# A change to a kernel

A Trainium2 kernel in raw Bass. Each change is traced through the code before it is run; then its result is given, and at the end why.

## The inputs

From the reference program:

~~~python
kernel_name = 'mk_gnn_resnorm_d2_gnn_r32_e8f6f0'
~~~

The reference program's inputs, by name, type and shape:

~~~text
x: float32 [512, 256]
src: int32 [16384]
dst: int32 [16384]
edge_attr_512: float32 [16384, 512]
L0_gnn_m0_w: float32 [512, 256]
L0_gnn_m0_b: float32 [256]
L0_gnn_m1_w: float32 [256, 256]
L0_gnn_m1_b: float32 [256]
L0_gnn_m2_w: float32 [256, 256]
L0_gnn_m2_b: float32 [256]
L0_gnn_d0_w: float32 [256, 1024]
L0_gnn_d0_b: float32 [1024]
L0_gnn_d1_w: float32 [1024, 1024]
L0_gnn_d1_b: float32 [1024]
L0_gnn_d2_w: float32 [1024, 256]
L0_gnn_d2_b: float32 [256]
L0_gnn_ln1_g: float32 [256]
L0_gnn_ln1_b: float32 [256]
L0_gnn_ln2_g: float32 [256]
L0_gnn_ln2_b: float32 [256]
L1_gnn_Wq: float32 [256, 256]
L1_gnn_Wk: float32 [256, 256]
L1_gnn_Wv: float32 [256, 256]
L1_gnn_O_w: float32 [256, 256]
L1_gnn_O_b: float32 [256]
L1_gnn_ln1_w: float32 [256]
L1_gnn_ln1_b: float32 [256]
L1_gnn_f1_w: float32 [256, 512]
L1_gnn_f1_b: float32 [512]
L1_gnn_f2_w: float32 [512, 256]
L1_gnn_f2_b: float32 [256]
L1_gnn_ln2_w: float32 [256]
L1_gnn_ln2_b: float32 [256]
L1_gnn_gru_w_ih: float32 [256, 768]
L1_gnn_gru_w_hh: float32 [256, 768]
L1_gnn_gru_b_ih: float32 [768]
L1_gnn_gru_b_hh: float32 [768]
~~~

## The kernel

This version passes the check below. Parts that the changes do not touch are left out, as marked.

~~~python
from contextlib import ExitStack
import concourse.bass as bass
from concourse import mybir
F32 = mybir.dt.float32
F32R = mybir.dt.float32r
BF16 = mybir.dt.bfloat16
FP16 = mybir.dt.float16
I32 = mybir.dt.int32
ALU = mybir.AluOpType
ACT = mybir.ActivationFunctionType
AX_X = mybir.AxisListType.X
P = 128
N = 512
H = 256
E = 16384
EIN = 512
D = 1024
HEADS = 8
DH = H // HEADS
BLK = 512
TB = BLK // P
NBLK = E // BLK
KE = EIN // P
KH = H // P
KD = D // P
NC = N // P
LN_EPS = 1e-5
PACK_BITS = 12
DIRECT = (NBLK - 2, NBLK - 1)
SORT_BLOCKS = (4,) * 6 + (3,) * 2
SORTS = len(SORT_BLOCKS)
SORT_FIRST = tuple(sum(SORT_BLOCKS[:s]) for s in range(SORTS))
COLS_SORT = max(SORT_BLOCKS) * TB
TILES = COLS_SORT + NC - 1
CHUNK = 5
SORT_TILES = tuple(n * TB + NC - 1 for n in SORT_BLOCKS)
CHUNKS = [(s, c, min(CHUNK, SORT_TILES[s] - c * CHUNK)) for s in range(SORTS) for c in range(-(-SORT_TILES[s] // CHUNK))]
NQ = len(CHUNKS)
PADS = NC - 1
D1_FIRST = KD - 6
HOTS_AT = NBLK - 12
COUNT_AFTER = (6, 13, 20, 26)
COUNTS = len(COUNT_AFTER) + 1
ROW = H + 3
COLS = {}
# ... lines 46 to 50 left out
NCOLS = _at
ROWS = {}
# ... lines 53 to 58 left out
NROWS = _at
def gnn_kernel(nc, x_rows_d, edges_d, src_d, dst_d, w0_d, w1_d, w2_d, m2b_d, cols_d, rows_d, d0_d, d1_d, d2_d,
               wqk_d, wv_d, wo_d, f1_d, f2_d, wih_d, whh_d, out_d):
    ctx = ExitStack()
    with ctx:
        mem = [ctx]
        def sb(name, shape, dt=F32):
            return mem[0].enter_context(nc.sbuf_tensor(name, shape, dt))
        def sem(name):
            return ctx.enter_context(nc.semaphore(name))
        x_rows = sb("x_rows", [P, NC, H])
# ... lines 70 to 138 left out
        iota = sb("iota", [P, N], FP16)
        no_edge = sb("no_edge", [P, ROW])
        edge_id = sb("edge_id", [P, E // P, ROW - H])
        no_weight = sb("no_weight", [P, P], FP16)
# ... lines 143 to 146 left out
        def flat(x, par):
            return x[:, par].rearrange("p k e -> p (k e)")
        HALF_X = KE * BLK // 2
# ... lines 150 to 157 left out
        res = sb("res", [P, NC, H])
# ... lines 159 to 174 left out
        d1_hi = sb("d1_hi", [P, KD, N], F32R)
# ... lines 176 to 208 left out
        second_mem.close()
        node_mem.close()
        mem[0] = ctx
        ps = ctx.enter_context(nc.psum_tensor("ps", [P, 8, 512], F32))
        SUM, CNT = 4, 6
        group_sum = ps[:, SUM:SUM + 2].rearrange("p b (h f) -> p (b h) f", h=2)
        group_cnt = ps[:, CNT:CNT + 2].rearrange("p b (h n) -> p (b h) n", h=2)
        sorted_d = nc.dram_tensor("sorted_rows", (SORTS * TILES * P, ROW), F32, kind="Internal").ap()
        SCORE_BANK, OUT_BANK = (2, 6, 2), (3, 1, 0)
        D0_BANK = (4, 6, 7, 5)
        GRU_BANKS = (0, 4, 6, 0)
        NODE_HALF = (range(0, NC // 2), range(NC // 2, NC))
        NH = N // 2
        HALF = (slice(0, NH), slice(NH, N))
        def col(name, i):
            at, _ = COLS[name]
            return cols[:, at + i:at + i + 1]
        def span(name):
            at, size = ROWS[name]
            return at, at + size
        def row(name, lo=0, n=None):
            at, size = ROWS[name]
            return rows[:, at + lo:at + lo + (n or size)]
        def product_rows(c):
            return ps[:, 4 + c, 0:H]
        def sum_rows(c):
            return group_sum[:, c]
        def turned_bank(half, k):
            return ps[:, 2 + half, k * NH:(k + 1) * NH]
        def row_half(r):
            return r.rearrange("p (a f) -> p a f", a=1).to_broadcast([P, NC // 2, H])
        def bias_row(i):
            return bias_sum[:, i]
        def row_all(name):
            return row(name).rearrange("p (a f) -> p a f", a=1).to_broadcast([P, NC, H])
# ... lines 244 to 257 left out
        gelu0, gelu1, gelu2 = sem("gelu0"), sem("gelu1"), sem("gelu2")
        gelu0_hi, gelu1_hi = sem("gelu0_hi"), sem("gelu1_hi")
        lo0_done, lo1_done = sem("lo0_done"), sem("lo1_done")
        m2_biased, ids_in = sem("m2_biased"), sem("ids_in")
        padded = [sem(f"padded{s}") for s in range(SORTS)]
        scattered = [sem("scattered0"), sem("scattered1")]
        reloaded = [sem("reloaded0"), sem("reloaded1")]
        sorted_hi_done, sorted_ready, sorted_summed = sem("sorted_hi_done"), sem("sorted_ready"), sem("sorted_summed")
        direct_split, direct_hot_done, direct_summed = sem("direct_split"), sem("direct_hot_done"), sem("direct_summed")
        count_out, count_step = sem("count_out"), sem("count_step")
        hat_ready, hat_turned, act_ready = sem("hat_ready"), sem("hat_turned"), sem("act_ready")
        skip_ready = sem("skip_ready")
        d0_done, d1_done, d2_done = sem("d0_done"), sem("d1_done"), sem("d2_done")
        gelu_out, gelu_split = sem("gelu_out"), sem("gelu_split")
        d1w_hi_done, d1w_split = sem("d1w_hi_done"), sem("d1w_split")
        d2w_hi_done, d2w_split = sem("d2w_hi_done"), sem("d2w_split")
        qkv_done, qkv_out = sem("qkv_done"), sem("qkv_out")
        scores_ready, exp_done = sem("scores_ready"), sem("exp_done")
        prod_ready, prod_summed = sem("prod_ready"), sem("prod_summed")
# ... lines 277 to 285 left out
        dve_step = sem("dve_step")
        var_ready, rstd_ready, halves = sem("var_ready"), sem("rstd_ready"), sem("halves")
        W = [slice(g * KH * H, (g + 1) * KH * H) for g in range(4)]
        K_HALF = (slice(0, KE // 2), slice(KE // 2, KE))
        block = ctx.enter_context(nc.Block())
        def wait(eng, s, value):
            if not isinstance(value, int) or value > 0:
                eng.wait_ge(s, value)
        LAG_PREP, LAG_SUM = 5, 6
        FIRST_PADS = 3
        COUNTS_OUT_AT = tuple(q + LAG_SUM + 1 for q in COUNT_AFTER[:-1])
        def bank_x(b):
            return 2 + b % 2
        def bank_y(b):
            return 3 - b % 2
        def last_of_sort(q):
            return q + 1 == NQ or CHUNKS[q + 1][0] != CHUNKS[q][0]
        def place_of(b, t):
            sort = max(s for s in range(SORTS) if SORT_FIRST[s] <= b)
            return sort * COLS_SORT + (b - SORT_FIRST[sort]) * TB + t
        @block.sync
        def _(sp):
            def load_x(b):
                wait(sp, x_lo_done, 2 * (b - 1))
                sp.dma_start(x_raw[:, b % 2].rearrange("p k e -> p (k e)"), edges_d[b]).then_inc(x_loaded[b % 2], 16)
            def reload(q):
                sort, c, n = CHUNKS[q]
                if c == 0:
                    past = SORT_FIRST[sort] + SORT_BLOCKS[sort]
                    for par in range(2):
                        sp.wait_ge(scattered[par], 64 * ((past + 1 - par) // 2))
                    sp.wait_ge(padded[sort], 16 * PADS)
                if q >= 2:
                    sp.wait_ge(sorted_ready, q - 1)
                at = (sort * TILES + CHUNK * c) * P
                sp.dma_start(sorted_raw[:, q % 2, 0:n], sorted_d[at:at + n * P].rearrange("(t p) f -> p t f", p=P)
                             ).then_inc(reloaded[q % 2], 16)
# ... lines 323 to 330 left out
            for b in range(NBLK):
                if b + 3 < NBLK:
                    load_x(b + 3)
                if b == NBLK - 6:
                    sp.dma_start(x_rows[:].rearrange("p c f -> p (c f)"), x_rows_d).then_inc(early_loaded, 16)
                    sp.dma_start(d0_w[:].rearrange("p a b -> p (a b)"), d0_d).then_inc(early_loaded, 16)
                    for s in range(SORTS):
# ... lines 338 to 341 left out
            for q in range(NBLK - LAG_PREP + 1, NQ):
                reload(q)
            sp.wait_ge(direct_summed, len(DIRECT))
            sp.dma_start(d1_w[:, D1_FIRST:].rearrange("p a b -> p (a b)"), d1_d[:, D1_FIRST * D:]).then_inc(d1_loaded, 16)
            for dst, src in ((w_ih, wih_d), (w_hh, whh_d)):
                sp.dma_start(dst[:].rearrange("p a b -> p (a b)"), src).then_inc(gru_loaded, 16)
            sp.wait_ge(d0_done, 2 * KD)
            sp.dma_start(d2_w, d2_d.rearrange("p (a b) -> p a b", b=H)).then_inc(d2_loaded, 16)
            sp.wait_ge(count_step, 1 + 4 * COUNTS)
            sp.dma_start(rows[:], rows_d.to_broadcast([P, NROWS])).then_inc(rows_loaded, 16)
            sp.wait_ge(d1_done, KD)
# ... lines 353 to 358 left out
        SECOND = 16 * 5
        @block.gpsimd
        def _(pool):
# ... lines 362 to 374 left out
            pool.iota(pad_no[:], [[0, 1], [0, SORTS], [P, PADS]], base=0, channel_multiplier=1,
                      allow_small_or_imprecise_dtypes=True)
            pool.iota(pad_row[:], [[TILES * P, SORTS], [P, PADS]], base=0, channel_multiplier=1,
                      allow_small_or_imprecise_dtypes=True)
            pool.iota(tile_no[:], [[0, SORTS], [CHUNK, TB], [1, CHUNK]], base=0, channel_multiplier=0,
                      allow_small_or_imprecise_dtypes=True).then_inc(consts, 1)
            pool.memset(count[:], 0.0).then_inc(count_step, 1)
            for b in range(DIRECT[0]):
                if b >= 2:
                    pool.wait_ge(scattered[b % 2], 64 * (b // 2))
                if b == 0:
                    pool.wait_ge(placed, 1)
                pool.tensor_copy(m2[:, b % 2, :, H:ROW], edge_id[:, b * TB:(b + 1) * TB]).then_inc(ids_in, 1)
                if b == FIRST_PADS:
                    pool.wait_ge(pads_placed, 1)
# ... lines 390 to 393 left out
                pool.wait_ge(ids_in, b + 1)
                for t in range(TB):
                    pool.wait_ge(gelu2, 2 * b + t // 2 + 1)
                    at = place_of(b, t)
                    pool.indirect_dma_start(out=sorted_d, out_offset=bass.IndirectOffsetOnAxis(ap=place[:, at:at + 1], axis=0),
                                            in_=m2[:, b % 2, t], in_offset=None).then_inc(scattered[b % 2], 16)
            pool.drain()
            norms = [0]
            def inverse_std(chunks):
                norms[0] += 1
                cs = slice(chunks[0], chunks[-1] + 1)
                pool.wait_ge(var_ready, norms[0])
                pool.tensor_tensor(rstd[:, cs], var_eps[:, cs], minus_half[:, cs], ALU.pow).then_inc(rstd_ready, 1)
            pool.wait_ge(direct_summed, len(DIRECT))
            pool.memset(minus_half, -0.5).then_inc(halves, 1)
            pool.wait_ge(halves, 1)
            inverse_std(NODE_HALF[0])
            inverse_std(NODE_HALF[1])
            pool.wait_ge(rows_loaded, 16)
            for i, (norm_bias, bias) in enumerate((("ln1_b", "d2_b"), ("t_ln1_b", "f2_b"))):
                pool.tensor_tensor(bias_sum[:, i], row(norm_bias), row(bias), ALU.add).then_inc(bias_sums, 2)
            for half in range(2):
                inverse_std(NODE_HALF[half])
                inverse_std(NODE_HALF[half])
            for _ in ("o", "f2"):
                for half in range(2):
                    inverse_std(NODE_HALF[half])
            for c in range(NC):
                inverse_std([c])
        @block.scalar
        def _(act):
# ... lines 425 to 428 left out
            def round_x(b):
                for h in range(2):
                    if h == 0:
                        act.wait_ge(x_loaded[b % 2], 16 * ((b + 1) // 2))
                        wait(act, l0_done, 2 * (b - 1))
                    nc.scalar.activation(x_hi[:, b % 2, K_HALF[h]], x_raw[:, b % 2, K_HALF[h]],
                                         ACT.Copy).then_inc(x_hi_done, 1)
            def gelu(done, out_hi, bank, bias, rest_done, rests, hi_signal, signal, b, m):
                act.wait_ge(done, 2 * b + m + 1)
                nc.scalar.activation(out_hi[:, m], ps[:, bank], ACT.Gelu, bias=col(bias, m)).then_inc(hi_signal, 1)
                wait(act, rest_done, rests)
                nc.scalar.activation(m_out[:, m], ps[:, bank], ACT.Gelu, bias=col(bias, m)).then_inc(signal, 1)
            def gelu_0(b, m):
                gelu(l0_done, m0_hi, (1, bank_x(b - 1))[m], "m0_b", lo1_done, 2 * (b - 1) + m + 1, gelu0_hi, gelu0, b, m)
            def gelu_1(b, m):
                gelu(l1_done, m1_hi, (0, bank_x(b))[m], "m1_b", lo0_done, 2 * b + m + 1, gelu1_hi, gelu1, b, m)
            def gelu_2(b, h):
                act.wait_ge(m2_biased, 2 * b + h + 1)
                if h == 0:
                    wait(act, scattered[b % 2], 64 * (b // 2))
                two = slice(2 * h, 2 * h + 2)
                rows_in = m2_in[:, h].rearrange("p (t f) -> p t f", t=2)
                last = nc.scalar.activation(m2[:, b % 2, two, 0:H], rows_in, ACT.Gelu)
                if b in DIRECT:
                    i = DIRECT.index(b)
                    act.wait_ge(x_lo_done, 2 * DIRECT[0] + 2)
                    act.wait_ge(l0_done, 2 * b + 2)
                    last = nc.scalar.activation(direct_hi[i][:, two], rows_in, ACT.Gelu)
                last.then_inc(gelu2, 1)
            def round_sorted(q):
                _, _, n = CHUNKS[q]
                act.wait_ge(reloaded[q % 2], 16 * (q // 2 + 1))
                wait(act, sorted_summed, q - 1)
                nc.scalar.activation(sorted_hi[:, q % 2, 0:n], sorted_raw[:, q % 2, 0:n, 0:H],
                                     ACT.Copy).then_inc(sorted_hi_done, 1)
            def counts_out(s):
                if s < COUNTS - 2:
                    act.wait_ge(sorted_summed, COUNT_AFTER[s] + 1)
                else:
                    act.wait_ge(direct_summed, s - COUNTS + 3)
                if s < COUNTS - 1:
                    wait(act, count_step, 1 + 4 * s)
                into = packed if s < COUNTS - 1 else packed_last
                for r in range(2):
                    nc.scalar.activation(into[:, r], ps[:, CNT + r], ACT.Copy).then_inc(count_out, 1)
            for g, ws in enumerate(W):
                act.wait_ge(w_loaded[g], 16)
# ... lines 476 to 484 left out
            for b in range(NBLK - 1):
                if b in COUNTS_OUT_AT:
                    counts_out(COUNTS_OUT_AT.index(b))
                gelu_1(b, 0)
                gelu_1(b, 1)
# ... lines 490 to 497 left out
            round_sorted(NQ - 4)
            gelu_1(NBLK - 1, 0)
            gelu_1(NBLK - 1, 1)
            round_sorted(NQ - 3)
            round_sorted(NQ - 2)
            counts_out(COUNTS - 2)
            gelu_2(NBLK - 1, 0)
            round_sorted(NQ - 1)
            gelu_2(NBLK - 1, 1)
            counts_out(COUNTS - 1)
            turned = [0]
            def affine(half, scale, bias):
                turned[0] += 1
                act.wait_ge(hat_turned, turned[0])
                for k in range(KH):
                    out, src = act_T[:, k, HALF[half]], turned_bank(half, k)
                    if scale:
                        nc.scalar.activation(out, src, ACT.Identity, bias=col(bias, k),
                                             scale=col(scale, k)).then_inc(act_ready, 1)
                    else:
                        nc.scalar.activation(out, src, ACT.Copy).then_inc(act_ready, 1)
            def round_d1w(m):
                if m >= 2:
                    act.wait_ge(d1_done, m - 1)
                nc.scalar.activation(d1w_hi[:, m % 2], d1_w[:, :, m * P:(m + 1) * P], ACT.Copy).then_inc(d1w_hi_done, 1)
            def gelu_split_out(i, out, bias, hi):
                if i >= 4:
                    act.wait_ge(gelu_split, i - 3)
                nc.scalar.activation(d_T[:, i % 4, 0:hi.shape[-1]], out, ACT.Gelu, bias=bias)
                nc.scalar.activation(hi, out, ACT.Gelu, bias=bias).then_inc(gelu_out, 1)
            act.wait_ge(early_loaded, 48)
            affine(0, "ln1_g", "ln1_b")
            for i in range(2 * KD):
                half, m = divmod(i, KD)
                if i == 2:
                    affine(1, "ln1_g", "ln1_b")
                if i in (8, 11):
                    act.wait_ge(d1_loaded, 16)
                    round_d1w(i // 11)
                act.wait_ge(d0_done, i + 1)
                gelu_split_out(i, ps[:, D0_BANK[m % 4], 0:NH], col("d0_b", m), d0_hi[:, m, HALF[half]])
            for m in range(KD):
                act.wait_ge(d1_done, m + 1)
                gelu_split_out(2 * KD + m, ps[:, m % 4], col("d1_b", m), d1_hi[:, m])
                if m + 2 < KD:
                    round_d1w(m + 2)
                if m in (3, 4):
                    act.wait_ge(d2_loaded, 16)
                    ks = slice((m - 3) * 4, (m - 3) * 4 + 4)
                    nc.scalar.activation(d2w_hi[:, ks], d2_w[:, ks], ACT.Copy).then_inc(d2w_hi_done, 1)
            act.wait_ge(bias_sums, 5)
            for out, at in ((b_hi_lo[0:33, 0:3 * H], span("b_ih")), (b_hi_lo[0:33, 3 * H:], (span("b_hh")[0] + 2 * H, span("b_hh")[1]))):
                nc.scalar.activation(out, rows[0:33, slice(*at)], ACT.Copy).then_inc(b_hi_done, 1)
            def qkv(c):
                act.wait_ge(qkv_done, c + 1)
                nc.scalar.activation(qk_rows[:, c], ps[:, c % 2], ACT.Copy).then_inc(qkv_out, 1)
                nc.scalar.activation(v_rows[:, c], ps[:, 4 + c % 2, 0:H], ACT.Copy).then_inc(qkv_out, 1)
# ... lines 555 to 559 left out
            def exponential(c, at):
                act.wait_ge(scores_ready, at)
                nc.scalar.activation(probs[:, c], probs[:, c], ACT.Exp, scale=float(DH) ** -0.5).then_inc(exp_done, 1)
            def sums_out(c, at):
                act.wait_ge(prod_summed, at)
                nc.scalar.activation(x1[:, c], ps[:, OUT_BANK[c], 0:H], ACT.Copy).then_inc(x1_out, 1)
# ... lines 566 to 583 left out
            for half in range(2):
                affine(half, "t_ln1_w", "t_ln1_b")
                for pair in range(2):
                    act.wait_ge(f1_done, 2 * half + pair + 1)
                    for m in (2 * pair, 2 * pair + 1):
                        nc.scalar.activation(f1_T[:, m, HALF[half]], ps[:, pair, (m % 2) * NH:(m % 2 + 1) * NH], ACT.Relu,
                                             bias=col("f1_b", m)).then_inc(f1_relu, 1)
            affine(0, "t_ln2_w", "t_ln2_b")
            for c in range(NC):
# ... lines 593 to 601 left out
        def _(dve):
            def rest_x(b, h):
                dve.wait_ge(x_hi_done, 2 * b + h + 1)
                ks = K_HALF[h]
                nc.vector.tensor_tensor(x_lo[:, b % 2, ks], x_raw[:, b % 2, ks], x_hi[:, b % 2, ks].bitcast(F32),
                                        ALU.subtract).then_inc(x_lo_done, 1)
            def rest_w(g):
                dve.wait_ge(w_hi_done, g + 1)
                nc.vector.tensor_tensor(w_lo[:, W[g]], w_raw[:, W[g]], w_hi[:, W[g]].bitcast(F32),
                                        ALU.subtract).then_inc(w_split, 1)
            idx_steps = [0]
            def idx(ins):
                idx_steps[0] += 1
                ins.then_inc(idx_step, 1)
            def idx_wait():
                dve.wait_ge(idx_step, idx_steps[0])
            GROUP, LOCAL, FAR, NEAR = range(4)
# ... lines 619 to 660 left out
            def group_tiles():
                one = slice(0, 1)
                for g in (1, 2, 3):
                    at = group_at[one, g].rearrange("p (s a b) -> p s a b", a=1, b=1).to_broadcast([1, SORTS, TB, CHUNK])
                    idx(nc.vector.tensor_tensor(tile_past[one, g - 1], tile_no[one], at, ALU.is_ge))
                idx_wait()
                idx(nc.vector.tensor_tensor(tile_past[one, 0], tile_past[one, 0], tile_past[one, 1], ALU.add))
                idx_wait()
                idx(nc.vector.tensor_tensor(tile_group[one], tile_past[one, 0], tile_past[one, 2], ALU.add))
            def place_edges():
                ranks = ps[:, CNT + 1].rearrange("p (g s c) -> p g s c", g=NC, s=SORTS)
                first = group_row[:].rearrange("p g (s a) -> p g s a", a=1).to_broadcast([P, NC, SORTS, COLS_SORT])
                idx(nc.vector.tensor_tensor(rank[:], ranks, first, ALU.add))
                idx_wait()
                idx(nc.vector.tensor_tensor(rank[:], rank[:], group_hot[:, :, :, COLS_SORT - 1:], ALU.mult))
                idx_wait()
                idx(nc.vector.tensor_reduce(place_f[:], rank[:].rearrange("p g s c -> p (s c) g"), AX_X, ALU.add))
                idx_wait()
                nc.vector.tensor_copy(place[:], place_f[:]).then_inc(placed, 1)
# ... lines 680 to 700 left out
            def rest(hi, lo, signal, done, b, m):
                dve.wait_ge(signal, 2 * b + m + 1)
                nc.vector.tensor_tensor(lo[:, m], m_out[:, m], hi[:, m].bitcast(F32), ALU.subtract).then_inc(done, 1)
            def rest_0(b, m):
                rest(m0_hi, m0_lo, gelu0, lo0_done, b, m)
            def rest_1(b, m):
                rest(m1_hi, m1_lo, gelu1, lo1_done, b, m)
            def biased(b, h):
                dve.wait_ge(l2_done, 2 * b + h + 1)
                wait(dve, gelu2, 2 * b + h - 1)
                two = [P, 2, H]
                nc.vector.tensor_tensor(m2_in[:, h].rearrange("p (t f) -> p t f", t=2),
                                        ps[:, (bank_y(b), 0)[h]].rearrange("p (t f) -> p t f", t=2),
                                        m2b[:].rearrange("p (a f) -> p a f", a=1).to_broadcast(two), ALU.add).then_inc(m2_biased, 1)
            def hot_src(q):
                _, _, n = CHUNKS[q]
                dve.wait_ge(reloaded[q % 2], 16 * (q // 2 + 1))
                wait(dve, sorted_summed, q - 1)
                every = iota[:, 0:P].rearrange("p (a n) -> p a n", a=1).to_broadcast([P, n, P])
                local = sorted_raw[:, q % 2, 0:n, H:H + 1].to_broadcast([P, n, P])
                nc.vector.tensor_tensor(src_hot[:, q % 2, 0:n], every, local, ALU.is_equal)
            def hot_dst(q, t):
                _, _, n = CHUNKS[q]
                if t < n:
                    near, unit = (sorted_raw[:, q % 2, t, H + i:H + i + 1] for i in (1, 2))
                    nc.vector.tensor_scalar(pack_hot[:, q % 2, t], iota[:, 0:2 * P], near, unit, ALU.is_equal, ALU.mult)
            def rest_sorted(q):
                _, _, n = CHUNKS[q]
                dve.wait_ge(sorted_hi_done, q + 1)
                nc.vector.tensor_tensor(sorted_lo[:, q % 2, 0:n], sorted_raw[:, q % 2, 0:n, 0:H],
                                        sorted_hi[:, q % 2, 0:n].bitcast(F32), ALU.subtract).then_inc(sorted_ready, 1)
            def direct_hots(i, t):
                at = i * TB + t
                nc.vector.tensor_scalar(direct_hot[:, i, t], iota[:], direct_src[:, at:at + 1], None, ALU.is_equal)
                near, unit = (edge_id[:, DIRECT[i] * TB + t, j:j + 1] for j in (1, 2))
                nc.vector.tensor_scalar(direct_pack[:, i, t], iota[:, 0:2 * P], near, unit, ALU.is_equal,
                                        ALU.mult).then_inc(direct_hot_done, 1)
            def rest_direct(b, h):
                i, two = DIRECT.index(b), slice(2 * h, 2 * h + 2)
                dve.wait_ge(gelu2, 2 * b + h + 1)
                nc.vector.tensor_tensor(direct_lo[i][:, two], m2[:, b % 2, two, 0:H], direct_hi[i][:, two].bitcast(F32),
                                        ALU.subtract).then_inc(direct_split, 1)
            def add_counts(s, r, far):
                dve.wait_ge(count_out, 2 * s + r + 1)
                dve.wait_ge(count_step, 1 + 4 * s + 2 * r + far)
                source = packed if s < COUNTS - 1 else packed_last
                field = part if s < COUNTS - 2 else part_late
                if far:
                    idx(nc.vector.tensor_scalar(field, source[:, r], PACK_BITS, None, ALU.logical_shift_right))
                else:
                    idx(nc.vector.tensor_scalar(field, source[:, r], (1 << PACK_BITS) - 1, None, ALU.bitwise_and))
                idx_wait()
                into = count[:, 2 * r:2 * r + 2, far * H:(far + 1) * H]
                nc.vector.tensor_tensor(into, into, field.rearrange("p (g n) -> p g n", g=2), ALU.add).then_inc(count_step, 1)
# ... lines 755 to 804 left out
            def prepare(q):
                hot_src(q)
                for t in range(CHUNK):
                    hot_dst(q, t)
                rest_sorted(q)
# ... lines 810 to 821 left out
            steps = [0]
            def step(ins):
                steps[0] += 1
                ins.then_inc(dve_step, 1)
                return steps[0]
            def link(ins):
                dve.wait_ge(dve_step, step(ins))
            def variance(chunks):
                cs = slice(chunks[0], chunks[-1] + 1)
                for c in chunks:
                    ins = nc.vector.bn_aggr(mean_var[:, c], stats[:, c])
                link(ins)
                nc.vector.tensor_scalar(var_eps[:, cs], mean_var[:, cs, 1], LN_EPS, None, ALU.add).then_inc(var_ready, 1)
                norms[0] += 1
            def moments(chunks):
                variance(chunks)
                dve.wait_ge(rstd_ready, norms[0])
            norms = [0]
            def normed(src, out, c):
                return nc.vector.tensor_scalar(out[:, c], src[:, c], mean_var[:, c, 0:1], rstd[:, c:c + 1],
                                               ALU.subtract, ALU.mult)
            def sums_and_stats(chunks, done, product, add):
                written = []
                for c in chunks:
                    dve.wait_ge(done, c + 1)
                    written.append(step(nc.vector.tensor_tensor(res[:, c], product(c), add[:, c], ALU.add)))
                for c, at in zip(chunks, written):
                    dve.wait_ge(dve_step, at)
                    ins = nc.vector.bn_stats(stats[:, c], res[:, c])
                link(ins)
            def norm(half, done, product, add):
                sums_and_stats(NODE_HALF[half], done, product, add)
                moments(NODE_HALF[half])
                hats_written(half, lambda c: normed(res, hat, c))
            hats = [0]
            def hats_written(half, one):
                for c in NODE_HALF[half]:
                    one(c).then_inc(hat_ready, 1)
                hats[0] += len(NODE_HALF[half])
            def rows_after(half, weight, bias, add, hat_count):
                dve.wait_ge(hat_ready, hat_count)
                cs = slice(2 * half, 2 * half + 2)
                out = skip if add else h_rows
                link(nc.vector.tensor_tensor(out[:, cs], hat[:, cs], row_half(row(weight)), ALU.mult))
                nc.vector.tensor_tensor(out[:, cs], out[:, cs], row_half(add if add else row(bias)), ALU.add).then_inc(skip_ready, 1)
                skips[0] += 1
            skips = [0]
            def rest_d1w(m):
                dve.wait_ge(d1w_hi_done, m + 1)
                nc.vector.tensor_tensor(d1w_lo[:, m % 2], d1_w[:, :, m * P:(m + 1) * P], d1w_hi[:, m % 2].bitcast(F32),
                                        ALU.subtract).then_inc(d1w_split, 1)
            def rest_gelu(i, n, hi, lo):
                dve.wait_ge(gelu_out, i + 1)
                nc.vector.tensor_tensor(lo, d_T[:, i % 4, 0:n], hi.bitcast(F32), ALU.subtract).then_inc(gelu_split, 1)
            dve.wait_ge(direct_summed, len(DIRECT))
            dve.wait_ge(early_loaded, 48)
            for half in range(2):
                written = [step(nc.vector.scalar_tensor_tensor(res[:, c], sum_rows(c), 1.0 / 30.0, x_rows[:, c], ALU.mult,
                                                               ALU.add)) for c in NODE_HALF[half]]
                for c, at in zip(NODE_HALF[half], written):
                    dve.wait_ge(dve_step, at)
                    last = nc.vector.bn_stats(stats[:, c], res[:, c])
                link(last)
                moments(NODE_HALF[half])
                hats_written(half, lambda c: normed(res, hat, c))
            for i in range(2 * KD):
                half, m = divmod(i, KD)
                rest_gelu(i, NH, d0_hi[:, m, HALF[half]], d0_lo[:, m, HALF[half]])
                if i in (10, 12):
                    rest_d1w(i // 12)
                if i in (3, 5, 7, 13):
                    piece = (3, 5, 7, 13).index(i)
                    add_counts(COUNTS - 2, piece // 2, piece % 2)
            for m in range(KD):
                rest_gelu(2 * KD + m, N, d1_hi[:, m], d1_lo[:, m])
                if m + 2 < KD:
                    rest_d1w(m + 2)
                if m < 2:
                    for far in range(2):
                        add_counts(COUNTS - 1, m, far)
                if m == 5:
                    dve.wait_ge(rows_loaded, 16)
                    dve.wait_ge(bias_sums, 4)
                    for half in range(2):
                        rows_after(half, "ln1_g", None, bias_row(0), hats[0])
                    link(nc.vector.tensor_tensor(x_rows[:], x_rows[:], row_all("ln2_b"), ALU.add))
                    ih, hh = (rows[0:33, at:at + 2 * H] for at in (span("b_ih")[0], span("b_hh")[0]))
                    nc.vector.tensor_tensor(ih, ih, hh, ALU.add).then_inc(bias_sums, 1)
# ... lines 910 to 919 left out
            for at in (0, 32):
                nc.vector.tensor_scalar(two_ones[at:at + 1], ident[at:at + 1], 0.0, 1.0, ALU.mult, ALU.add).then_inc(b_split, 1)
            dve.wait_ge(b_hi_done, 2)
            lo = b_hi_lo[32:33]
# ... lines 924 to 928 left out
            def between_norms(chunks):
                marks = [step(nc.vector.scalar_tensor_tensor(res[:, c], res[:, c], mean_var[:, c, 0:1], row("ln2_g"),
                                                             ALU.subtract, ALU.mult)) for c in chunks]
                for i, c in enumerate(chunks):
                    dve.wait_ge(dve_step, marks[i])
                    marks[i] = step(nc.vector.scalar_tensor_tensor(res[:, c], res[:, c], rstd[:, c:c + 1], x_rows[:, c],
                                                                   ALU.mult, ALU.add))
                for i, c in enumerate(chunks):
                    dve.wait_ge(dve_step, marks[i])
                    ins = nc.vector.bn_stats(stats[:, c], res[:, c])
                link(ins)
# ... lines 940 to 949 left out
            def score_products(c):
                dve.wait_ge(qkv_out, 2 * c + 1)
                q = qk_rows[:, c, 0:H].rearrange("p (d h a) -> p d h a", h=HEADS, a=1).to_broadcast(score_pairs)
                k = qk_rows[:, c, H:2 * H].rearrange("p (d a g) -> p d a g", a=1, g=HEADS).to_broadcast(score_pairs)
                view = prod[c].rearrange("p (d h g) -> p d h g", h=HEADS, g=HEADS)
                return nc.vector.tensor_tensor(view, q, k, ALU.mult)
            def scores(c, at):
                dve.wait_ge(prod_summed, at)
                part_sums = ps[:, SCORE_BANK[c], 0:H].rearrange("p (d r) -> p r d", d=4)
                link(nc.vector.tensor_reduce(probs[:, c].rearrange("p h g -> p (h g)"), part_sums, AX_X, ALU.add))
            def each_g(t, c):
                return t[:, c * HEADS:(c + 1) * HEADS].rearrange("p (r a) -> p r a", a=1).to_broadcast([P, HEADS, HEADS])
            def less_top(c):
                link(nc.vector.tensor_reduce(top[:, c * HEADS:(c + 1) * HEADS], probs[:, c], AX_X, ALU.max))
                nc.vector.tensor_tensor(probs[:, c], probs[:, c], each_g(top, c), ALU.subtract).then_inc(scores_ready, 1)
            def softmax(c, at):
                dve.wait_ge(exp_done, at)
                one = slice(c * HEADS, (c + 1) * HEADS)
                link(nc.vector.tensor_reduce(total[:, one], probs[:, c], AX_X, ALU.add))
                link(nc.vector.reciprocal(total[:, one], total[:, one]))
                link(nc.vector.tensor_tensor(probs[:, c], probs[:, c], each_g(total, c), ALU.mult))
            def out_products(c):
                dve.wait_ge(qkv_out, 2 * c + 2)
                sm = probs[:, c].rearrange("p h (g a) -> p g h a", a=1).to_broadcast(pairs)
                v = v_rows[:, c].rearrange("p (g a d) -> p g a d", a=1, g=HEADS).to_broadcast(pairs)
                nc.vector.tensor_tensor(prod[c].rearrange("p (g h d) -> p g h d", h=HEADS, g=HEADS), sm, v,
                                        ALU.mult).then_inc(prod_ready, 1)
            dve.wait_ge(second_loaded, SECOND)
            dve.wait_ge(d2_done, NC)
# ... lines 979 to 1025 left out
            def keep_part(c):
                dve.wait_ge(rz_sig, c + 1)
                link(nc.vector.tensor_tensor(kept[:, c], h_rows[:, c], rz[:, c, H:2 * H], ALU.mult))
                return step(nc.vector.tensor_tensor(kept[:, c], kept[:, c], xp[:, c], ALU.add))
            def candidate_in(c):
                dve.wait_ge(gru_done, c + 1)
                bank = GRU_BANKS[c] + 1
                link(nc.vector.tensor_tensor(cand[:, c], ps[:, bank, H:2 * H], rz[:, c, 0:H], ALU.mult))
                nc.vector.tensor_tensor(cand[:, c], cand[:, c], ps[:, bank, 0:H], ALU.add).then_inc(cand_ready, 1)
            def gru_out(c, kept_at):
                dve.wait_ge(cand_tanh, c + 1)
                link(nc.vector.tensor_tensor(res[:, c], one_less_z[:, c], cand[:, c], ALU.mult))
                dve.wait_ge(dve_step, kept_at)
                link(nc.vector.tensor_tensor(res[:, c], res[:, c], kept[:, c], ALU.add))
                link(nc.vector.bn_stats(stats[:, c], res[:, c]))
                variance([c])
            def out_written(c):
                dve.wait_ge(rstd_ready, norms[0])
                normed(res, hat, c).then_inc(out_ready, 1)
            for c in range(NC):
                kept_at = keep_part(c)
# ... lines 1047 to 1052 left out
        def _(pe):
            def w(n, k, m, part):
                at = ((0, KE, KE + KH)[n] + k) * H
                return part[:, at + m * P:at + (m + 1) * P]
            def passes(a_hi, a_lo, b_hi, b_lo):
                return (a_hi, b_hi), (a_hi, b_lo), (a_lo, b_hi)
            def layer_0(b, m):
                out = ps[:, (1, bank_x(b - 1))[m]]
                for k in range(KE):
                    if m == 0 and k % 2 == 0:
                        pe.wait_ge(x_lo_done, 2 * b + k // 2 + 1)
                        if b == 0:
                            pe.wait_ge(w_split, k // 2 + 1)
                    ops = passes(w(0, k, m, w_hi), w(0, k, m, w_lo), x_hi[:, b % 2, k], x_lo[:, b % 2, k])
                    for i, (left, right) in enumerate(ops):
                        last = nc.tensor.matmul(out, left, right, start=(k == 0 and i == 0), stop=(k == KE - 1 and i == 2))
                last.then_inc(l0_done, 1)
# ... lines 1070 to 1109 left out
            def rank_edges():
                pe.wait_ge(group_ready, 1)
                flat = group_hot[:].rearrange("p g s c -> p (g s) c")
                own = flat[:, :, COLS_SORT - 1:]
                nc.tensor.matmul(ps[:, CNT], all_ones[:], own, start=True, stop=True)
                for d in range(COLS_SORT):
                    last = nc.tensor.matmul(ps[:, CNT + 1], all_ones[:] if d else before_me[:],
                                            flat[:, :, COLS_SORT - 1 - d:2 * COLS_SORT - 1 - d], start=(d == 0),
                                            stop=(d == COLS_SORT - 1))
                last.then_inc(ranked, 1)
            def clear(bank):
                nc.tensor.matmul(ps[:, bank], no_weight[:], iota[:], start=True, stop=True, skip_group_check=True)
            def groups_of(q):
                sort, c, n = CHUNKS[q]
                _, groups = nc.values_load_multi_w_load_instructions(
                    tile_group[0:1, sort, c, 0:n], engines=[mybir.EngineType.PE], min_val=0, max_val=NC - 1)
                return groups
            def sum_sorted(q, groups=None):
                sort, c, n = CHUNKS[q]
                if q == 0:
                    pe.wait_ge(pads_placed, 1)
                    clear(SUM)
                    clear(SUM + 1)
                if q == 0 or q - 1 in COUNT_AFTER:
                    if q:
                        pe.wait_ge(count_out, 2 * COUNT_AFTER.index(q - 1) + 2)
                    clear(CNT)
                    clear(CNT + 1)
                groups = groups or groups_of(q)
                pe.wait_ge(sorted_ready, q + 1)
                for t in range(n):
                    g = bass.ds(groups[t], 1)
                    hot = src_hot[:, q % 2, t]
                    nc.tensor.matmul(group_sum[:, g], hot, sorted_hi[:, q % 2, t], start=False, stop=False,
                                     skip_group_check=True)
                    nc.tensor.matmul(group_sum[:, g], hot, sorted_lo[:, q % 2, t], start=False, stop=True,
                                     skip_group_check=True)
                    last = nc.tensor.matmul(group_cnt[:, g], hot, pack_hot[:, q % 2, t], start=False, stop=True,
                                            skip_group_check=True)
                last.then_inc(sorted_summed, 1)
            def sum_direct(b):
                i = DIRECT.index(b)
                for t in range(TB):
                    pe.wait_ge(direct_hot_done, i * TB + t + 1)
                    if t % 2 == 0:
                        pe.wait_ge(direct_split, 2 * i + t // 2 + 1)
                    for g in range(NC):
                        hot = direct_hot[:, i, t, g * P:(g + 1) * P]
                        nc.tensor.matmul(group_sum[:, g], hot, direct_hi[i][:, t], start=False, stop=False, skip_group_check=True)
                        nc.tensor.matmul(group_sum[:, g], hot, direct_lo[i][:, t], start=False, stop=True, skip_group_check=True)
                        last = nc.tensor.matmul(group_cnt[:, g], hot, direct_pack[:, i, t], start=False, stop=True,
                                                skip_group_check=True)
                last.then_inc(direct_summed, 1)
            def keep_warm(products, bank):
                for _ in range(products):
                    nc.tensor.matmul(ps[:, bank, 0:P], ident[:], ident[:], start=True, stop=True)
            pe.wait_ge(ident_ready, 1)
            keep_warm(16, 0)
            layer_0(0, 0)
            layer_0(0, 1)
            rank_edges()
            late_groups = {}
# ... lines 1172 to 1180 left out
                    sum_sorted(b - LAG_SUM)
            layer_1(NBLK - 1)
            sum_sorted(NQ - 5, late_groups[NQ - 5])
            sum_sorted(NQ - 4, late_groups[NQ - 4])
            sum_direct(DIRECT[0])
            layer_2(NBLK - 1)
            for q in range(NQ - 3, NQ):
                sum_sorted(q, late_groups[q])
            sum_direct(DIRECT[1])
            pe.wait_ge(count_out, 2 * COUNTS)
            keep_warm(24, 7)
            hats = [0]
            acts = [0]
            def turn_rows(src, half):
                for i, c in enumerate(NODE_HALF[half]):
                    hats[0] += 1
                    pe.wait_ge(hat_ready, hats[0])
                    for k in range(KH):
                        last = nc.tensor.transpose(turned_bank(half, k)[:, i * P:(i + 1) * P], src[:, c, k * P:(k + 1) * P],
                                                   ident[:])
                last.then_inc(hat_turned, 1)
                acts[0] += KH
                return acts[0]
            def to_columns(weights, chunks, m, rhs, half, out):
                for k in range(chunks):
                    last = nc.tensor.matmul(out, weights[:, k, m * P:(m + 1) * P], rhs[:, k, HALF[half]], start=(k == 0),
                                            stop=(k == chunks - 1))
                return last
            def to_rows(lhs, chunks, weights, half, done):
                for c in NODE_HALF[half]:
                    for k in range(chunks):
                        last = nc.tensor.matmul(product_rows(c), lhs[:, k, c * P:(c + 1) * P], weights[:, k],
                                                start=(k == 0), stop=(k == chunks - 1))
                    last.then_inc(done, 1)
            pe.wait_ge(early_loaded, 48)
            turned = [turn_rows(hat, 0), None]
            for i in range(2 * KD):
                half, m = divmod(i, KD)
                if i == 2:
                    turned[1] = turn_rows(hat, 1)
                if m == 0:
                    pe.wait_ge(act_ready, turned[half])
                if i >= 4:
                    pe.wait_ge(gelu_out, i - 3)
                to_columns(d0_w, KH, m, act_T, half, ps[:, D0_BANK[m % 4], 0:NH]).then_inc(d0_done, 1)
            for m in range(KD):
                if m >= 4:
                    pe.wait_ge(gelu_out, 2 * KD + m - 3)
                pe.wait_ge(d1w_split, m + 1)
                for k in range(KD):
                    if m == 0:
                        pe.wait_ge(gelu_split, KD + k + 1)
                    ops = passes(d1w_hi[:, m % 2, k], d1w_lo[:, m % 2, k], d0_hi[:, k], d0_lo[:, k])
                    for i, (a, b) in enumerate(ops):
                        last = nc.tensor.matmul(ps[:, m % 4], a, b, start=(k == 0 and i == 0),
                                                stop=(k == KD - 1 and i == 2))
                last.then_inc(d1_done, 1)
            pe.wait_ge(d2w_split, 2)
            for c in range(NC):
                for k in range(KD):
                    if c == 0:
                        pe.wait_ge(gelu_split, 2 * KD + k + 1)
                    e = slice(c * P, (c + 1) * P)
                    ops = passes(d1_hi[:, k, e], d1_lo[:, k, e], d2w_hi[:, k], d2w_lo[:, k])
                    for i, (a, b) in enumerate(ops):
                        last = nc.tensor.matmul(product_rows(c), a, b, start=(k == 0 and i == 0),
                                                stop=(k == KD - 1 and i == 2))
                last.then_inc(d2_done, 1)
            keep_warm(14, 0)
            turned = [turn_rows(xp, 0), None]
            pe.wait_ge(second_loaded, SECOND)
            pe.wait_ge(wqk_ready, 1)
            def qkv(c):
                pe.wait_ge(act_ready, turned[c // 2])
                if c >= 2:
                    pe.wait_ge(qkv_out, 2 * c - 2)
                if c == NC - 1:
                    pe.wait_ge(wv_ready, 1)
                qk_w, v_w = (wqk, wv_turned) if c == NC - 1 else (wqk_turned, wv)
                for bank, weights, width in ((c % 2, qk_w, 2 * H), (4 + c % 2, v_w, H)):
                    for k in range(KH):
                        last = nc.tensor.matmul(ps[:, bank, 0:width], act_T[:, k, c * P:(c + 1) * P], weights[:, k],
                                                start=(k == 0), stop=(k == KH - 1))
                last.then_inc(qkv_done, 1)
            sums = [0]
            def add_up(c, bank):
                sums[0] += 1
                pe.wait_ge(prod_ready, sums[0])
                for j in range(HEADS):
                    last = nc.tensor.matmul(ps[:, bank, 0:H], ident[:], prod[c][:, j * H:(j + 1) * H],
                                            start=(j == 0), stop=(j == HEADS - 1))
                last.then_inc(prod_summed, 1)
            def gather(s):
                if s < NC - 1:
                    pe.wait_ge(x1_out, s + 1)
                else:
                    pe.wait_ge(x1_ready, 1)
                for c in range(NC):
                    last = nc.tensor.matmul(product_rows(c), count[:, s, c * P:(c + 1) * P], x1[:, s], start=(s == 0),
                                            stop=(s == NC - 1))
                    if s == NC - 1 and c % 2:
                        last.then_inc(gathered, 1)
# ... lines 1283 to 1292 left out
            add_up(1, OUT_BANK[1])
            pe.wait_ge(count_step, 1 + 4 * COUNTS)
            gather(0)
            add_up(2, OUT_BANK[2])
# ... lines 1297 to 1321 left out
            def gate_biases(c):
                if GRU_BANKS[c] in GRU_BANKS[:c]:
                    first = GRU_BANKS.index(GRU_BANKS[c])
                    pe.wait_ge(rz_sig, first + 1)
                    pe.wait_ge(cand_ready, first + 1)
                for i, at in ((0, 0), (1, 2 * H)):
                    nc.tensor.matmul(ps[:, GRU_BANKS[c] + i], two_ones[0:33], b_hi_lo[0:33, at:at + 2 * H], start=True,
                                     stop=False, skip_group_check=True)
# ... lines 1330 to 1350 left out
def kernel(**inputs):
# ... lines 1352 to 1355 left out
    def chunked(w):
        return np.ascontiguousarray(w.reshape(-1, P, w.shape[1]).transpose(1, 0, 2).reshape(P, -1))
# ... lines 1358 to 1381 left out
    aps = [nc.dram_tensor(f"in_{n}_dram", v.shape, mybir.dt.from_np(v.dtype), kind="ExternalInput").ap() for n, v in data]
    out = nc.dram_tensor("out_dram", (NC, P, H), F32, kind="ExternalOutput").ap()
# ... lines 1384 to 1387 left out
~~~

## The check

Each version is built for the chip and then run in the instruction-level simulator with its race detector on. The run must end, and the outputs must be finite and agree with the reference within bounds. A version can fail by a data race, a semaphore race, a deadlock, NaN or inf, wrong values, a read of memory that it has not written, or a refusal by the build. The simulator fills memory that was never written with NaN and refuses most reads of bytes that still belong to an earlier tile.

## Change 1, to the kernel above

~~~diff
--- before.py
+++ after.py
@@ -215,7 +215,8 @@
         group_cnt = ps[:, CNT:CNT + 2].rearrange("p b (h n) -> p (b h) n", h=2)
         sorted_d = nc.dram_tensor("sorted_rows", (SORTS * TILES * P, ROW), F32, kind="Internal").ap()
         SCORE_BANK, OUT_BANK = (2, 6, 2), (3, 1, 0)
-        D0_BANK = (4, 6, 7, 5)
+        D0_BANK = (0, 1, 6, 7)
+        D1_BANK = (4, 5, 2, 3)
         GRU_BANKS = (0, 4, 6, 0)
         NODE_HALF = (range(0, NC // 2), range(NC // 2, NC))
         NH = N // 2
@@ -264,6 +265,7 @@
         reloaded = [sem("reloaded0"), sem("reloaded1")]
         sorted_hi_done, sorted_ready, sorted_summed = sem("sorted_hi_done"), sem("sorted_ready"), sem("sorted_summed")
         direct_split, direct_hot_done, direct_summed = sem("direct_split"), sem("direct_hot_done"), sem("direct_summed")
+        group_summed = sem("group_summed")
         count_out, count_step = sem("count_out"), sem("count_step")
         hat_ready, hat_turned, act_ready = sem("hat_ready"), sem("hat_turned"), sem("act_ready")
         skip_ready = sem("skip_ready")
@@ -404,7 +406,7 @@
                 cs = slice(chunks[0], chunks[-1] + 1)
                 pool.wait_ge(var_ready, norms[0])
                 pool.tensor_tensor(rstd[:, cs], var_eps[:, cs], minus_half[:, cs], ALU.pow).then_inc(rstd_ready, 1)
-            pool.wait_ge(direct_summed, len(DIRECT))
+            pool.wait_ge(direct_summed, 1)
             pool.memset(minus_half, -0.5).then_inc(halves, 1)
             pool.wait_ge(halves, 1)
             inverse_std(NODE_HALF[0])
@@ -504,7 +506,6 @@
             gelu_2(NBLK - 1, 0)
             round_sorted(NQ - 1)
             gelu_2(NBLK - 1, 1)
-            counts_out(COUNTS - 1)
             turned = [0]
             def affine(half, scale, bias):
                 turned[0] += 1
@@ -527,6 +528,7 @@
                 nc.scalar.activation(hi, out, ACT.Gelu, bias=bias).then_inc(gelu_out, 1)
             act.wait_ge(early_loaded, 48)
             affine(0, "ln1_g", "ln1_b")
+            counts_out(COUNTS - 1)
             for i in range(2 * KD):
                 half, m = divmod(i, KD)
                 if i == 2:
@@ -538,7 +540,7 @@
                 gelu_split_out(i, ps[:, D0_BANK[m % 4], 0:NH], col("d0_b", m), d0_hi[:, m, HALF[half]])
             for m in range(KD):
                 act.wait_ge(d1_done, m + 1)
-                gelu_split_out(2 * KD + m, ps[:, m % 4], col("d1_b", m), d1_hi[:, m])
+                gelu_split_out(2 * KD + m, ps[:, D1_BANK[m % 4]], col("d1_b", m), d1_hi[:, m])
                 if m + 2 < KD:
                     round_d1w(m + 2)
                 if m in (3, 4):
@@ -873,11 +875,14 @@
             def rest_gelu(i, n, hi, lo):
                 dve.wait_ge(gelu_out, i + 1)
                 nc.vector.tensor_tensor(lo, d_T[:, i % 4, 0:n], hi.bitcast(F32), ALU.subtract).then_inc(gelu_split, 1)
-            dve.wait_ge(direct_summed, len(DIRECT))
+            dve.wait_ge(direct_summed, 1)
             dve.wait_ge(early_loaded, 48)
             for half in range(2):
-                written = [step(nc.vector.scalar_tensor_tensor(res[:, c], sum_rows(c), 1.0 / 30.0, x_rows[:, c], ALU.mult,
-                                                               ALU.add)) for c in NODE_HALF[half]]
+                written = []
+                dve.wait_ge(group_summed, 2 * half + 2)
+                for c in NODE_HALF[half]:
+                    written.append(step(nc.vector.scalar_tensor_tensor(res[:, c], sum_rows(c), 1.0 / 30.0, x_rows[:, c],
+                                                                       ALU.mult, ALU.add)))
                 for c, at in zip(NODE_HALF[half], written):
                     dve.wait_ge(dve_step, at)
                     last = nc.vector.bn_stats(stats[:, c], res[:, c])
@@ -1149,17 +1154,20 @@
                 last.then_inc(sorted_summed, 1)
             def sum_direct(b):
                 i = DIRECT.index(b)
-                for t in range(TB):
-                    pe.wait_ge(direct_hot_done, i * TB + t + 1)
-                    if t % 2 == 0:
-                        pe.wait_ge(direct_split, 2 * i + t // 2 + 1)
-                    for g in range(NC):
+                for g in range(NC):
+                    for t in range(TB):
+                        if g == 0:
+                            pe.wait_ge(direct_hot_done, i * TB + t + 1)
+                        if g == 0 and t % 2 == 0:
+                            pe.wait_ge(direct_split, 2 * i + t // 2 + 1)
                         hot = direct_hot[:, i, t, g * P:(g + 1) * P]
                         nc.tensor.matmul(group_sum[:, g], hot, direct_hi[i][:, t], start=False, stop=False, skip_group_check=True)
                         nc.tensor.matmul(group_sum[:, g], hot, direct_lo[i][:, t], start=False, stop=True, skip_group_check=True)
                         last = nc.tensor.matmul(group_cnt[:, g], hot, direct_pack[:, i, t], start=False, stop=True,
                                                 skip_group_check=True)
-                last.then_inc(direct_summed, 1)
+                    if b == DIRECT[-1]:
+                        last.then_inc(group_summed, 1)
+                nc.tensor.matmul(ps[:, 1, 0:P], no_weight[:], iota[:, 0:P], start=True, stop=True).then_inc(direct_summed, 1)
             def keep_warm(products, bank):
                 for _ in range(products):
                     nc.tensor.matmul(ps[:, bank, 0:P], ident[:], ident[:], start=True, stop=True)
@@ -1187,8 +1195,6 @@
             for q in range(NQ - 3, NQ):
                 sum_sorted(q, late_groups[q])
             sum_direct(DIRECT[1])
-            pe.wait_ge(count_out, 2 * COUNTS)
-            keep_warm(24, 7)
             hats = [0]
             acts = [0]
             def turn_rows(src, half):
@@ -1220,6 +1226,8 @@
                     turned[1] = turn_rows(hat, 1)
                 if m == 0:
                     pe.wait_ge(act_ready, turned[half])
+                if i == 2:
+                    pe.wait_ge(count_out, 2 * COUNTS)
                 if i >= 4:
                     pe.wait_ge(gelu_out, i - 3)
                 to_columns(d0_w, KH, m, act_T, half, ps[:, D0_BANK[m % 4], 0:NH]).then_inc(d0_done, 1)
@@ -1232,10 +1240,11 @@
                         pe.wait_ge(gelu_split, KD + k + 1)
                     ops = passes(d1w_hi[:, m % 2, k], d1w_lo[:, m % 2, k], d0_hi[:, k], d0_lo[:, k])
                     for i, (a, b) in enumerate(ops):
-                        last = nc.tensor.matmul(ps[:, m % 4], a, b, start=(k == 0 and i == 0),
+                        last = nc.tensor.matmul(ps[:, D1_BANK[m % 4]], a, b, start=(k == 0 and i == 0),
                                                 stop=(k == KD - 1 and i == 2))
                 last.then_inc(d1_done, 1)
             pe.wait_ge(d2w_split, 2)
+            pe.wait_ge(gelu_out, 2 * KD + KD - 2)
             for c in range(NC):
                 for k in range(KD):
                     if c == 0:
~~~

### Trace

**Step 1. The diff in order.**
- `D0_BANK` goes from (4,6,7,5) to (0,1,6,7). New `D1_BANK = (4,5,2,3)` replaces banks 0..3 for the d1 product.
- New semaphore `group_summed`.
- Pool: the wait before `memset(minus_half)` drops from `direct_summed` 2 to 1.
- ACT: `counts_out(COUNTS - 1)` moves behind `affine(0, ...)`. d1 gelu reads `D1_BANK[m % 4]`.
- DVE: waits for `direct_summed` 1, then `group_summed` 2 or 4 per half, before reading `sum_rows(c)`.
- PE: `sum_direct` loops g outside and t inside. `group_summed` rises per g for block 31. A zero matmul to bank 1 increments `direct_summed`.
- PE: `wait_ge(count_out, 2 * COUNTS)` and `keep_warm(24, 7)` leave their place. The wait reappears at d0 i=2.
- PE: d1 writes `D1_BANK`, and `gelu_out` 22 is waited for before d2.

**Step 2. Do the reordered loops of `sum_direct` keep their waits?** For i=0, g=0: t=0 waits for `direct_hot_done` 1 and `direct_split` 1, t=2 for 3 and 2, t=3 for 4. For i=1, g=0: `direct_hot_done` 5..8 and `direct_split` 3, 4. Groups 1..3 reuse the same tiles after these waits on the same queue. Each group still receives four t of hi, lo and count. All have `start=False`, so the sums keep adding onto cleared banks, in the same t order within a group.

**Step 3. Is DVE reading a bank that PE is writing?** `group_sum[:, c]` is bank 4 for c=0,1 and bank 5 for c=2,3. `group_summed` reaches 2 after the last matmul of g=1. PE then writes groups 2 and 3: bank 5 for sums and bank 7 for counts. DVE half 0 reads bank 4 only. Half 1 waits for 4, after the last bank 5 write. The Trainium skill's TensorE page says matmuls complete in program order, so the increment on the count matmul covers the sum matmuls before it. No collision here.

**Step 4. The added zero matmul.** It multiplies `no_weight[:]` (fp16, [P,P]) with `iota[:, 0:P]` (fp16) into 128 fp32 columns of bank 1. These are the operands of `clear`, legal for TensorE. Does bank 1 hold something unread? Its last data is `layer_0(31, 0)`, read twice by `gelu_0`. Layer 1 consumes `m0_hi` and `m0_lo`, and `m0_lo` follows `rest_0`, which waits for the second gelu. The wait inside `layer_1` is left out, but the consumed data implies it. The first zero matmul follows `layer_1(NBLK - 1)`; the second has no reader. `direct_summed` therefore reaches 1 and 2, both after all matmuls of the respective block.

**Step 5. `counts_out(3)` and the clears.** NQ is 6*4 + 2*3 = 30. `counts_out(3)` waits for `direct_summed` 1 and reads banks 6 and 7. `sum_sorted(27)` waits for `count_out` 2*3+2 = 8 before it clears them. The new matmul precedes that wait, so no cycle is made.

**Step 6. Can the moved `counts_out(4)` deadlock?** PE after `sum_direct(31)`: waits `early_loaded`, `turn_rows(hat, 0)` into bank 2 (hats 1 and 2), then i=0 waits `act_ready` 2. ACT serves `affine(0)` on `hat_turned` 1 and then `counts_out(4)` on `direct_summed` 2, already reached on PE. PE runs i=0 and i=1 into banks 0 and 1, then `turn_rows(hat, 1)` into bank 3, then waits for `count_out` 10. DVE half 1 needs only `group_summed` 4 and Pool. DVE's `add_counts(4, ...)` comes in the d1 loop, long after. Nothing in the chain returns to itself.

**Step 7. Does the removed count wait expose a bank?** Until i=2, PE writes banks 2, 0, 1 and 3; ACT reads 6 and 7. Bank 6 is first written at i=2 and bank 7 at i=3, both behind `count_out` 10. Bank 0 last held layer 2's second half of block 31. `biased(31, 1)` leads to `gelu_2`, then `rest_direct`, then `direct_split` 4, which PE waited for. Bank 2 held `bank_y(31)` = 2, covered by `biased(31, 0)`. Bank 3 held layer 1's second output, read before layer 2 could use it.

**Step 8. d0 recycling.** i=4 reuses bank 0 after `gelu_out` 1, i=6 bank 6 after 3, i=15 bank 7 after 12. Index i-4 has its increment at i-3, so each previous read is finished.

**Step 9. d1 banks.** m=0 writes bank 4. DVE read it before hats 1 and 2, which PE consumed. m=1 writes bank 5, read before hats 3 and 4. Banks 2 and 3 were read by `affine`, closed by `act_ready` 2 and 4. d0's unread banks 0, 1, 6, 7 are disjoint. m=4 reuses bank 4 after `gelu_out` 17, the count of m=0; m=7 reuses bank 3 after 20. ACT and PE use the same `D1_BANK[m % 4]`.

**Step 10. d2 over d1's banks.** `product_rows` is 4+c. Bank 4 last holds m=4 (`gelu_out` 21), bank 5 holds m=5 (22). The added wait is 16+8-2 = 22, which covers both. Banks 6 and 7 last held d0 i=14 and 15, counts 15 and 16. `keep_warm(14, 0)` writes bank 0, last d0 i=12. `turn_rows(xp, ...)` writes banks 2 and 3, last m=6 and m=7, behind `gelu_split` 24 in d2. No missing wait.

**Step 11. SBUF written earlier than before.** While PE runs groups 2 and 3 of block 31, it reads `direct_hot[:, 1]`, `direct_hi[1]`, `direct_lo[1]` and `direct_pack[:, 1]`. DVE now writes `res`, `stats`, `mean_var`, `var_eps` and `hat` in that time, and Pool writes `rstd`. Pool's `memset(minus_half, -0.5)` may even run during layer 2 of block 31 and sorted chunks 27..29. Do these share bytes? The allocation lines and the regions behind `second_mem` and `node_mem` are left out, so neither overlap nor separation can be formed. `act_T` and `d0_hi` are written only after PE's turns, hence after all direct matmuls. The SP load of `d1_w[:, D1_FIRST:]` keeps its wait for 2.

**Step 12. Late `packed_last` and semaphores.** `packed_last` is written by ACT after `affine(0)`; DVE reads it behind `count_out` 9 and 10, and the earlier version already ran it beside the DVE norm. `group_summed` has one incrementing engine and monotone waits 2 and 4. `direct_summed` likewise comes from PE only.

**Step 13. Weighing.** No printed line shows a wrong value, a cycle or a bank conflict. The riskiest new access with full evidence is DVE's read of bank 4 during the direct sums, closed by `dve.wait_ge(group_summed, 2 * half + 2)`. The d2 write over bank 5 is closed by `gelu_out` 22. The remaining doubt is a data race through shared SBUF of `minus_half`, `res` or `hat`. The forecast is a pass, with that race as the alternative.

Verdict before the run: it passes the check (chance of passing: 69 in 100).

### Result

The version passed the check. It also gave the right result on a Trainium2 chip.

## Why change 1 passed

A near version failed with a data race:

~~~text
PsumBankConflict: PSUM bank conflict (core 0): DVE READ(ps) and the earlier PE WRITE(ps) both use PSUM bank 4, partitions 0-31, and nothing orders them: the earlier instruction is PE instruction #2469 and engine DVE is only synchronized with PE instructions through #2458.
Prior Instruction I-9881 :  PE Matmult out=[dt.float32@ps_set+2304:[[4096, 128], [1, 256]]] in=[dt.float32r@x_hi_set+3840:[[4096, 128], [1, 256]], dt.float32r@direct_hot_set+3712:[[4096, 128], [1, 128]]] start_tensor_calc=False stop_tensor_calc=True tile_size=(128, 128) tile_position=(0, 0) 
[cut]
~~~

From that version to this one:

~~~diff
--- before.py
+++ after.py
@@ -880,6 +880,6 @@
             for half in range(2):
                 written = []
+                dve.wait_ge(group_summed, 2 * half + 2)
                 for c in NODE_HALF[half]:
-                    dve.wait_ge(group_summed, c + 1)
                     written.append(step(nc.vector.scalar_tensor_tensor(res[:, c], sum_rows(c), 1.0 / 30.0, x_rows[:, c],
                                                                        ALU.mult, ALU.add)))
~~~

The weakest place is the DVE read of `sum_rows(c)` during block 31's direct sums. `group_sum` packs two groups per bank: 0 and 1 in bank 4, 2 and 3 in bank 5. `dve.wait_ge(group_summed, 2 * half + 2)` waits for 2 before bank 4 is read and 4 before bank 5. By then PE has moved to banks 5 and 7, or has finished. The TensorE page says matmuls complete in program order, so the increment on each group's last count matmul covers its sum matmuls.

The near version waited for `c + 1`. At c=0 that is 1, so DVE could read group 0 while PE still wrote group 1 in the same bank. The message fits: `ps_set+2304` is 4*512 + 256, group 1's half of bank 4, and `stop_tensor_calc=True` with `x_hi_set` input fits the `direct_lo` matmul. #2469 is the eleventh after #2458, and t=3's lo product is the eleventh of a group's twelve.

The deciding rule, from the PSUM page and the message, is that different columns of one bank still collide. The old kernel waited for `direct_summed` 2 before any such read.

The moved banks are held by `count_out` 10 before d0 writes 6 and 7, and by `gelu_out` 22 before d2 writes 4 and 5.

The trace in hindsight. The forecast was right. Step 3 decided it: it mapped groups to banks and showed that value 2 comes after both writers of bank 4. Steps 7 to 10 close the reassigned banks with counts that recompute correctly. Step 11 left open whether `minus_half`, `res`, `stats` or `hat` share bytes with the direct operands, since the allocations are left out; the pass of the race detector shows no data race through them in the simulator, and the right result on the chip shows no harm there. Step 4 leaned on the left-out `layer_1` wait, and step 7's bank 3 claim likewise rested on left-out lines of `layer_1` and `layer_2`.

To carry over. When a consumer is let in before a whole PSUM accumulation ends, map each partial result to its bank and make the wait cover every group that shares the bank, not just the columns read.
